# A change to a kernel

A Trainium2 kernel in Tile for eight cores. Each change is traced through the code before it is run; then its result is given, and at the end why.

## The inputs

From the reference program:

~~~python
kernel_name = 'mk_hybrid_d1_jaxref_r4_43a904'
~~~

The reference program's inputs, by name, type and shape, before any split over the cores:

~~~text
L0_attn_a_x: bfloat16 [2, 1024, 512]
L0_attn_a_W_qkv: bfloat16 [1536, 512]
L0_attn_a_b_qkv: bfloat16 [1536]
L0_attn_a_W_out: bfloat16 [512, 512]
L0_attn_a_b_out: bfloat16 [512]
L0_attn_b_w_qkv: bfloat16 [512, 1536]
L0_attn_b_b_qkv: bfloat16 [1536]
L0_attn_b_w_proj: bfloat16 [512, 512]
L0_attn_b_b_proj: bfloat16 [512]
L0_ffn_w_gate: bfloat16 [2048, 512]
L0_ffn_w_up: bfloat16 [2048, 512]
L0_ffn_w_down: bfloat16 [512, 2048]
~~~

## The kernel

This version passes the check below.

~~~python
from concourse import mybir
import concourse.bass as bass
F32 = mybir.dt.float32
BF = mybir.dt.bfloat16
I16 = mybir.dt.int16
AF = mybir.ActivationFunctionType
ALU = mybir.AluOpType
GROUPS = [list(range(8))]
SCALE = 32 ** -0.5
def input_shard_spec():
    return {"L0_attn_a_x": ("core_a", None, None)}
def kernel(tc, ins, outs):
    nc = tc.nc
    out = outs[0]
    x = ins["L0_attn_a_x"]
    PS = bass.MemoryType.PSUM
    pid = nc.partition_id()
    seq = pid // 4
    chunk = pid % 4
    import contextlib
    es = contextlib.ExitStack()
    with es:
        con = es.enter_context(tc.tile_pool(name="con", bufs=1))
        dram = es.enter_context(tc.tile_pool(name="dram", bufs=1, space=bass.MemoryType.DRAM))
        wk = es.enter_context(tc.tile_pool(name="wk", bufs=3))
        mmp = es.enter_context(tc.tile_pool(name="mmp", bufs=3, space=PS))
        sp = es.enter_context(tc.tile_pool(name="sp", bufs=2, space=PS))
        op_ = es.enter_context(tc.tile_pool(name="op", bufs=2, space=PS))
        yp = es.enter_context(tc.tile_pool(name="yp", bufs=1, space=PS))
        ident = con.tile([128, 128], BF, name="ident")
        nc.gpsimd.memset(ident[:], 0.0)
        nc.gpsimd.affine_select(out=ident[:], in_=ident[:], pattern=[[-1, 128]], base=0, channel_multiplier=1,
                                compare_op=ALU.not_equal, fill=1.0)
        half = con.tile([128, 1], F32, name="half")
        nc.gpsimd.memset(half[:], -0.5)
        wide = con.tile([128, 4, 32], F32, name="wide")
        nc.gpsimd.memset(wide[:], -1.0)
        nc.gpsimd.affine_select(out=wide[:], in_=wide[:], pattern=[[32, 4], [1, 32]], base=0, channel_multiplier=-1,
                                compare_op=ALU.is_ge, fill=0.0)
        QB = [con.tile([128, 4, 4, 128], BF, name=f"qb{t}") for t in range(2)]
        NPD = 3
        PD = [[con.tile([128, 4, 128], BF, name=f"pd{n}{b}") for b in range(4)] for n in range(NPD)]
        nc.gpsimd.memset(QB[0][:], 0.0)
        for n in range(NPD):
            for b in range(1, 4):
                nc.gpsimd.memset(PD[n][b][:, :, 0:32 * b], 0.0)
        xs = [con.tile([128, 4, 512], BF, name=f"xs{h}") for h in range(2)]
        for n in range(4):
            (nc.scalar if n % 2 else nc.sync).dma_start(out=xs[0][:, n, :], in_=x[0, 128 * n:128 * n + 128, :])
        ba, bb = ins["L0_attn_a_b_qkv"], ins["L0_attn_b_b_qkv"]
        def bias_pp(src, n, name, eng):
            t = con.tile([128, n], BF, name=name + "b")
            eng.dma_start(out=t[:], in_=src.rearrange("(g p) -> p g", p=128))
            return t, con.tile([128, n], F32, name=name)
        def bias_bc(src, name, eng):
            t = con.tile([128, 512], BF, name=name)
            eng.dma_start(out=t[:], in_=src.rearrange("(o n) -> o n", o=1).broadcast_to([128, 512]))
            return t
        bqk_, bv, bo, wout = {}, {}, {}, {}
        bqk_["a"] = bias_pp(ba[0:1024], 8, "bqka", nc.scalar)
        bv["a"] = bias_bc(ba[1024:1536], "bva", nc.scalar)
        wqa = [con.tile([128, 4, 512], BF, name=f"wqa{i}") for i in range(3)]
        W = ins["L0_attn_a_W_qkv"]
        xob = con.tile([128, 2, 512], BF, name="xob")
        xv = x[0].rearrange("(t b c r) d -> c b r t d", t=2, b=4, c=4)
        nc.sync.dma_start_transpose(out=wqa[1][:], in_=W[512:1024, :])
        nc.sync.dma_start_transpose(out=wqa[0][:], in_=W[0:512, :])
        nc.sync.dma_start(out=xs[1][:], in_=x[0, 512:1024, :].rearrange("(n p) d -> p n d", p=128))
        nc.sync.dma_start_transpose(out=wqa[2][:], in_=W[1024:1536, :])
        for b in range(4):
            nc.scalar.dma_start(out=xob[32 * b:32 * b + 32, :, :], in_=xv[bass.ds(chunk, 1), b].rearrange("c r t d -> (c r) t d"))
        wout["a"] = con.tile([128, 4, 512], BF, name="wouta")
        wout["b"] = con.tile([128, 4, 512], BF, name="woutb")
        nc.sync.dma_start_transpose(out=wout["a"][:], in_=ins["L0_attn_a_W_out"][:, :])
        bo["a"] = bias_bc(ins["L0_attn_a_b_out"][:], "boa", nc.sync)
        bqk_["b"] = bias_pp(bb[0:1024], 8, "bqkb", nc.sync)
        bv["b"] = bias_bc(bb[1024:1536], "bvb", nc.sync)
        bo["b"] = bias_bc(ins["L0_attn_b_b_proj"][:], "bob", nc.sync)
        bqk = {l: v[1] for l, v in bqk_.items()}
        wg = con.tile([128, 4, 2048], BF, name="wg")
        wu = con.tile([128, 4, 2048], BF, name="wu")
        wd = con.tile([128, 16, 512], BF, name="wd")
        nc.sync.dma_start_transpose(out=wg[:], in_=ins["L0_ffn_w_gate"][:, :])
        nc.sync.dma_start_transpose(out=wu[:], in_=ins["L0_ffn_w_up"][:, :])
        nc.sync.dma_start_transpose(out=wd[:], in_=ins["L0_ffn_w_down"][:, :])
        wqb = con.tile([128, 4, 1536], BF, name="wqb")
        nc.sync.dma_start(out=wqb[:], in_=ins["L0_attn_b_w_qkv"].rearrange("(k p) n -> p k n", p=128))
        nc.sync.dma_start(out=wout["b"][:], in_=ins["L0_attn_b_w_proj"].rearrange("(k p) n -> p k n", p=128))
        now = [8000.0]
        def run(gen):
            for _ in gen:
                pass
        def sched(gens):
            ready = [0.0] * len(gens)
            conds = [None] * len(gens)
            live = list(range(len(gens)))
            while live:
                can = [i for i in live if conds[i] is None or conds[i]()]
                go = [i for i in can if ready[i] <= now[0]]
                if not go:
                    now[0] = min(ready[i] for i in can)
                    continue
                i = go[0]
                conds[i] = None
                step = next(gens[i], None)
                if step is None:
                    live.remove(i)
                elif callable(step):
                    conds[i] = step
                elif isinstance(step, tuple):
                    now[0] += step[0]
                    ready[i] = now[0] + step[1]
                else:
                    ready[i] = step
        events = {}
        def when(*names):
            yield lambda: all(n in events for n in names)
            yield max(events[n] for n in names)
        def fire(name, delay=0):
            events[name] = now[0] + delay
            return
            yield
        def layernorm(src, xT, box=None):
            st = wk.tile([128, 6], F32, name="st")
            mv = wk.tile([128, 2], F32, name="mv")
            ve = wk.tile([128, 1], F32, name="ve")
            rs = wk.tile([128, 1], F32, name="rs")
            xn = wk.tile([128, 512], BF, name="xnl", bufs=2)
            nc.vector.bn_stats(st[:], src)
            nc.vector.bn_aggr(mv[:], st[:])
            nc.vector.tensor_scalar(ve[:], mv[:, 1:2], 1e-5, None, op0=ALU.add)
            pw = nc.gpsimd.tensor_tensor(rs[:], ve[:], half[:], op=ALU.pow)
            if box is not None:
                box.append(pw)
            yield 0, 1600
            nc.vector.tensor_scalar(xn[:], src, mv[:, 0:1], rs[:], op0=ALU.subtract, op1=ALU.mult)
            yield 0, 600
            transpose4(xn[:], xT[:], nc.vector)
            yield 264, 600
        def after(cc, ins):
            for sig in cc.barrier_signals:
                tc.add_manual_dep(sig, ins.ins.name, mybir.DependencyInfo(
                    mybir.DependencyClass.NoSync, mybir.DependencyReason.DATA), reason="signal order")
        def transpose4(src, dst, eng):
            pt = mmp.tile([128, 4, 128], BF, name="pt", tag="mm")
            for k in range(4):
                nc.tensor.transpose(pt[:, k, :], src[:, 128 * k:128 * k + 128], ident[:])
            if eng is nc.scalar:
                nc.scalar.copy(dst, pt[:])
            else:
                nc.vector.tensor_copy(dst, pt[:])
        pdn = [0]
        def make_q(l, t, wq, xnT):
            ps = mmp.tile([128, 4, 128], F32, name="psq", tag="mm")
            for g in range(4):
                for k in range(4):
                    nc.tensor.matmul(ps[:, g, :], lhsT=wq(k, g), rhs=xnT(k), start=k == 0, stop=k == 3)
                yield 264, 0
            q = wk.tile([128, 4, 128], BF, name="q", bufs=2)
            nc.vector.tensor_tensor(q[:], ps[:], bqk[l][:, 0:4].unsqueeze(2).to_broadcast([128, 4, 128]), op=ALU.add)
            for j in range(4):
                sl = slice(32 * j, 32 * j + 32)
                nc.vector.tensor_copy(QB[t][sl, :, j, :], q[sl, :, :])
        def nosync(inst, earlier, why):
            tc.add_manual_dep(inst.ins, earlier.ins.name, mybir.DependencyInfo(
                mybir.DependencyClass.NoSync, mybir.DependencyReason.DATA), reason=why)
        def attention(l, t, KT, V, kbs, O, part=None, keep=None, slack=0):
            units = [(g, kb) for g in range(4) for kb in kbs]
            obs, Ps = {}, {}
            opener = [None]
            def scores(u):
                g, kb = u
                b = kb - 4 * t
                s = sp.tile([128, 4, 128], F32, name="s")
                if b < 0:
                    P = wk.tile([128, 4, 128], BF, name="pf", bufs=6)
                    nc.tensor.matmul(s[:], lhsT=KT(g, kb), rhs=QB[t][:, g, :, :], start=True, stop=True)
                    nc.scalar.activation(P[:], s[:], AF.Exp, scale=SCALE)
                else:
                    if b == 0:
                        pdn[0] += 1
                    P = PD[pdn[0] % NPD][b]
                    nc.tensor.matmul(s[:, :, 32 * b:], lhsT=KT(g, kb), rhs=QB[t][:, g, :, 32 * b:], start=True, stop=True)
                    nc.scalar.activation(P[:, :, 32 * b:], s[:, :, 32 * b:], AF.Exp, scale=SCALE)
                    pm = P[:, :, 32 * b:32 * b + 32]
                    nc.vector.tensor_tensor(pm.bitcast(I16), pm.bitcast(I16), mask[:], op=ALU.bitwise_and)
                Ps[u] = P
                return 512 - 128 * max(b, 0)
            def values(u):
                g, kb = u
                gp = g // 2
                if g % 2 == 0 and kb == kbs[0]:
                    obs[gp] = op_.tile([128, 8, 33], F32, name="ob", tag="acc")
                ob, P = obs[gp], Ps.pop(u)
                for j in range(4):
                    h = 4 * g + j
                    first = h % 8 == 0 and kb == kbs[0]
                    mm = nc.tensor.matmul(ob[:, h % 8, :], lhsT=P[:, j, :], rhs=V(kb, h), start=first,
                                          stop=h % 8 == 7 and kb == kbs[-1], skip_group_check=True)
                    if first:
                        opener[0] = mm
                    elif kb == kbs[0]:
                        nosync(mm, opener[0], "bank opener")
                if g % 2 == 0 or kb != kbs[-1]:
                    return
                if keep is not None:
                    nc.vector.tensor_copy(keep[gp][:], ob[:])
                    return
                acc = ob
                if part is not None:
                    acc = part[gp]
                    nc.vector.tensor_tensor(acc[:], acc[:], ob[:], op=ALU.add)
                rc = wk.tile([128, 8], F32, name="rc")
                nc.vector.reciprocal(rc[:], acc[:, :, 32])
                nc.vector.tensor_tensor(O[:, 8 * gp:8 * gp + 8, :], acc[:, :, 0:32],
                                        rc[:].unsqueeze(2).to_broadcast([128, 8, 32]), op=ALU.mult)
            LAG = 4
            for i in range(len(units) + LAG):
                pe = act = 0
                if i < len(units):
                    n = scores(units[i])
                    pe, act = n / 1.95, (n + 61) / 1.2
                else:
                    act = 400
                if i >= LAG:
                    values(units[i - LAG])
                    pe += 100
                yield pe, max(act, 330) - pe + slack
        def proj(l, O, res, dst):
            oT = wk.tile([128, 4, 128], BF, name="oT", bufs=2)
            yield 0, 600
            transpose4(O[:].rearrange("p h d -> p (h d)"), oT[:], nc.vector)
            yield 264, 600
            ps = mmp.tile([128, 512], F32, name="psy", tag="mm")
            for k in range(4):
                nc.tensor.matmul(ps[:], lhsT=oT[:, k, :], rhs=wout[l][:, k, :], start=k == 0, stop=k == 3)
            nc.vector.tensor_tensor(dst, ps[:], res, op=ALU.add)
            yield 1050, 800
        def ffn(xT, x1, dst, lag=2, start=0, dstart=0, before=None, name=None):
            y = None
            pend = []
            yield start
            def down():
                nonlocal y
                p, hh = pend.pop(0)
                if p == 0:
                    y = yp.tile([128, 512], F32, name="y")
                for i in range(2):
                    nc.tensor.matmul(y[:], lhsT=hh[:, i, :], rhs=wd[:, 2 * p + i, :], start=p + i == 0, stop=p == 7 and i == 1)
                    yield 262, 0
            for p in range(8):
                gu = mmp.tile([128, 4, 128], F32, name="gu", tag="mm")
                for w, wt in enumerate((wg, wu)):
                    for i in range(2):
                        for k in range(4):
                            nc.tensor.matmul(gu[:, 2 * w + i, :], lhsT=wt[:, k, 256 * p + 128 * i:256 * p + 128 * i + 128],
                                             rhs=xT[:, k, :], start=k == 0, stop=k == 3)
                        if (w, i) != (1, 1):
                            yield 264, 0
                th = wk.tile([128, 2, 128], F32, name="th")
                nc.scalar.activation(th[:], gu[:, 0:2, :], AF.Tanh, scale=0.5)
                sg = wk.tile([128, 2, 128], F32, name="sg")
                nc.vector.scalar_tensor_tensor(sg[:], th[:], 1.0, gu[:, 0:2, :], op0=ALU.add, op1=ALU.mult)
                hh = wk.tile([128, 2, 128], BF, name="hh", bufs=8)
                nc.vector.tensor_tensor(hh[:], sg[:], gu[:, 2:4, :], op=ALU.mult)
                yield 264, 0
                pend.append((p, hh))
                if len(pend) > lag:
                    if pend[0][0] == 0:
                        yield dstart
                        if before is not None:
                            yield from when(before)
                    yield from down()
            while pend:
                if len(pend) == 1:
                    yield 0, 700
                yield from down()
            nc.vector.scalar_tensor_tensor(dst, y[:], 0.5, x1, op0=ALU.mult, op1=ALU.add)
            if name is not None:
                yield from fire(name)
            yield 0, 800
        def newT(n):
            return con.tile([128, 4, 128], BF, name=f"xT{n}")
        xnT = [con.tile([128, 4, 512], BF, name=f"xnT{h}") for h in range(2)]
        KTa = [con.tile([128, 4, 512], BF, name=f"kta{h}") for h in range(2)]
        Va = [con.tile([128, 4, 528], BF, name=f"va{t}") for t in range(2)]
        X = [con.tile([128, 512], F32, name=f"xres{t}") for t in range(2)]
        RB = [con.tile([128, 512], F32, name=f"rb{t}") for t in range(2)]
        def prep_r(t):
            rb = nc.gpsimd.tensor_tensor(RB[t][:], xob[:, t, :], bo["a"][:], op=ALU.add)
            nosync(rb, norm[1].pw, "after the norm")
        class Norm:
            def __init__(self, t):
                self.t = t
                self.ve = wk.tile([128, 4], F32, name="ve4", bufs=2)
                self.mv = [wk.tile([128, 2], F32, name="mv4", bufs=8) for n in range(4)]
                self.rs = wk.tile([128, 4], F32, name="rs4", bufs=2)
            def stats(self, n):
                st = wk.tile([128, 6], F32, name="st")
                ve, mv = self.ve, self.mv
                nc.vector.bn_stats(st[:], xs[self.t][:, n, :])
                nc.vector.bn_aggr(mv[n][:], st[:])
                nc.vector.tensor_scalar(ve[:, n:n + 1], mv[n][:, 1:2], 1e-5, None, op0=ALU.add)
                if n % 2:
                    self.pw = nc.gpsimd.tensor_tensor(self.rs[:, n - 1:n + 1], ve[:, n - 1:n + 1], half[:].to_broadcast([128, 2]), op=ALU.pow)
            def apply(self, n):
                xn = wk.tile([128, 512], BF, name="xn", bufs=5)
                nc.vector.tensor_scalar(xn[:], xs[self.t][:, n, :], self.mv[n][:, 0:1], self.rs[:, n:n + 1], op0=ALU.subtract, op1=ALU.mult)
                return xn
        def tr_a(t, n, xn):
            transpose4(xn[:], xnT[t][:, :, 128 * n:128 * n + 128], nc.scalar)
        def xo_a(t):
            xo = wk.tile([128, 4, 128], BF, name="xo", bufs=2)
            for k in range(4):
                nc.vector.tensor_copy(xo[:, k, :].rearrange("p (b r) -> p b r", b=4),
                                      xnT[t][:, k, :].rearrange("p (b c r) -> p b c r", b=4, c=4)[:, :, bass.ds(chunk, 1), :].rearrange("p b c r -> p b (c r)"))
            return xo
        def k_a(t, eng):
            for g in range(4):
                ps = mmp.tile([128, 512], F32, name="psk", tag="mm")
                for k in range(4):
                    nc.tensor.matmul(ps[:], lhsT=wqa[1][:, k, 128 * g:128 * g + 128], rhs=xnT[t][:, k, :], start=k == 0, stop=k == 3)
                    if k < 3:
                        yield 262, 0
                if eng is nc.scalar:
                    nc.scalar.activation(KTa[t][:, g, :], ps[:], AF.Identity, bias=bqk["a"][:, 4 + g:5 + g])
                else:
                    nc.vector.tensor_scalar(KTa[t][:, g, :], ps[:], bqk["a"][:, 4 + g:5 + g], None, op0=ALU.add)
                yield 262, 0
        def v_a(t):
            for n in range(4):
                ps = mmp.tile([128, 512], F32, name="psv", tag="mm")
                for k in range(4):
                    nc.tensor.matmul(ps[:], lhsT=xnT[t][:, k, 128 * n:128 * n + 128], rhs=wqa[2][:, k, :], start=k == 0, stop=k == 3)
                    if k < 3:
                        yield 262, 0
                nc.vector.tensor_tensor(Va[t][:, n, :].rearrange("p (h d) -> p h d", d=33)[:, :, 0:32], ps[:].rearrange("p (h d) -> p h d", d=32),
                                        bv["a"][:].rearrange("p (h d) -> p h d", d=32), op=ALU.add)
                yield 262, 0
        def q_a(t, xo):
            return make_q("a", t, lambda k, g: wqa[0][:, k, 128 * g:128 * g + 128], lambda k: xo[:, k, :])
        KTf = lambda g, kb: KTa[kb // 4][:, g, 128 * (kb % 4):128 * (kb % 4) + 128]
        Vf = lambda kb, h: Va[kb // 4][:, kb % 4, 33 * h:33 * h + 33]
        KVd = [dram.tile([8, 128, 1040], BF, name=f"kvd{t}") for t in range(2)]
        Vb = Va
        ktr = [None, None]
        def kv_b(t, xT, box):
            kv = wk.tile([128, 1040], BF, name="kv", bufs=2)
            nc.gpsimd.memset(kv[:, 512:].rearrange("p (h d) -> p h d", d=33)[:, :, 32:33], 1.0)
            ps = mmp.tile([128, 4, 128], F32, name="psk2", tag="mm")
            for g in range(4):
                for k in range(4):
                    nc.tensor.matmul(ps[:, g, :], lhsT=wqb[:, k, 512 + 128 * g:640 + 128 * g], rhs=xT[:, k, :], start=k == 0, stop=k == 3)
                if g < 3:
                    yield 264, 0
            nc.vector.tensor_tensor(kv[:, 0:512].rearrange("p (g c) -> p g c", g=4), ps[:],
                                    bqk["b"][:, 4:8].unsqueeze(2).to_broadcast([128, 4, 128]), op=ALU.add)
            yield 264, 0
            ps = mmp.tile([128, 512], F32, name="psv2", tag="mm")
            for k in range(4):
                nc.tensor.matmul(ps[:], lhsT=xT[:, k, :], rhs=wqb[:, k, 1024:1536], start=k == 0, stop=k == 3)
                if k < 3:
                    yield 262, 0
            nc.vector.tensor_tensor(kv[:, 512:].rearrange("p (h d) -> p h d", d=33)[:, :, 0:32], ps[:].rearrange("p (h d) -> p h d", d=32),
                                    bv["b"][:].rearrange("p (h d) -> p h d", d=32), op=ALU.add)
            with tc.collective(replica_groups=GROUPS, shared_outs=[KVd[t][:]], sems=1) as cc:
                after(cc, box[0])
                inc = cc.remote_dma_broadcast_einops(KVd[t][:], kv[:], remote_sem=cc.sems[0], repeat="R p f -> S R p f")
                cc.wait_inc(cc.sems[0], inc, acquire=[KVd[t][:]])
            rb = nc.gpsimd.tensor_tensor(RB[t][:], X[t][:], bo["b"][:], op=ALU.add)
            nosync(rb, box[0], "after the norm")
            yield from fire(f"sent{t}")
            yield 262, 0
            yield from make_q("b", t, lambda k, g: wqb[:, k, 128 * g:128 * g + 128], lambda k: xT[:, k, :])
        def recv(t):
            src = KVd[t][bass.ds(seq * 4, 4), :, :]
            ktr[t] = wk.tile([128, 4, 512], BF, name="ktr", bufs=2)
            nc.sync.dma_start(out=ktr[t][:], in_=src[:, :, 0:512].rearrange("i p f -> p i f"))
            for i in range(4):
                nc.sync.dma_start(out=Vb[t][32 * i:32 * i + 32, :, :],
                                  in_=KVd[t][bass.ds(seq * 4 + i, 1), :, 512:].rearrange("o (b r) f -> r (o b) f", r=32))
        def sort_k(t):
            nc.vector.tensor_copy(KTa[t][:].rearrange("p g (b i r) -> p i (g b) r", i=4, r=32), ktr[t][:].rearrange("p i (n r) -> p i n r", r=32))
        def final(t, xT, box, **kw):
            yo = wk.tile([128, 512], BF, name="yo", bufs=2)
            yield from ffn(xT, X[t][:], yo[:], **kw)
            ya = wk.tile([128, 8, 512], BF, name="ya", bufs=1)
            part = [slice(64 * h, 64 * h + 64) for h in range(2)]
            with tc.collective(replica_groups=GROUPS, shared_outs=[ya[:]], sems=2) as cc:
                after(cc, box[0])
                inc = [cc.remote_dma_broadcast_einops(ya[p], yo[p], remote_sem=cc.sems[h], repeat="R p f -> S p R f") for h, p in enumerate(part)]
                for h, p in enumerate(part):
                    cc.wait_inc(cc.sems[h], inc[h], acquire=[ya[p]])
            ov = out[:, :, :].rearrange("s (t b c r) d -> t b r s c d", t=2, b=4, c=4)
            for b in range(4):
                for s in range(2):
                    eng = nc.scalar if t and s else nc.sync
                    eng.dma_start(out=ov[t, b, :, s], in_=ya[32 * b:32 * b + 32, 4 * s:4 * s + 4, :])
        def newO():
            return wk.tile([128, 16, 32], BF, name="O", bufs=2)
        from itertools import chain
        with tc.manual_schedule(engines={mybir.EngineType.PE, mybir.EngineType.Activation, mybir.EngineType.DVE}):
            warm = mmp.tile([128, 512], F32, name="warm", tag="mm")
            for _ in range(14):
                nc.tensor.matmul(warm[:], lhsT=ident[:], rhs=QB[0][:, 0, :, :], start=True, stop=True)
            norm = [Norm(t) for t in range(2)]
            xn = []
            for n in range(3):
                norm[0].stats(n)
            for n in range(4):
                if n == 2:
                    norm[0].stats(3)
                xn.append(norm[0].apply(n))
            for t in range(2):
                m = nc.gpsimd.memset(Va[t][:].rearrange("p n (h d) -> p n h d", d=33)[:, :, :, 32:33], 1.0)
                nosync(m, norm[0].pw, "after the norm")
            m = nc.gpsimd.memset(QB[1][:], 0.0)
            nosync(m, norm[0].pw, "after the norm")
            for n in range(4):
                tr_a(0, n, xn[n])
            nc.vector.tensor_copy(bqk["a"][:], bqk_["a"][0][:])
            widei = con.tile([128, 4, 32], I16, name="widei")
            nc.vector.tensor_copy(widei[:], wide[:])
            mask = con.tile([128, 4, 32], I16, name="mask")
            for h in range(4):
                nc.vector.tensor_copy(mask[:, h, :], widei[:, bass.ds(chunk, 1), :].rearrange("p o r -> p (o r)"))
            run(k_a(0, nc.scalar))
            xo = xo_a(0)
            for n in range(4):
                norm[1].stats(n)
            def first():
                yield from q_a(0, xo)
                xn = [norm[1].apply(n) for n in range(4)]
                prep_r(0)
                prep_r(1)
                fill = v_a(0)
                for n in range(4):
                    for _ in range(4):
                        yield next(fill)
                    tr_a(1, n, xn[n])
                    yield 264, 0
                yield from fill
                nc.vector.tensor_copy(bqk["b"][:], bqk_["b"][0][:])
                yield from fire("v0")
                yield from k_a(1, nc.scalar)
                yield from q_a(1, xo_a(1))
                yield from v_a(1)
                yield from fire("v1")
            xT = {n: newT(n) for n in ("a0", "a1", "b0", "b1")}
            xT["f0"], xT["f1"] = xT["a0"], xT["a1"]
            box = {n: [] for n in xT}
            Op = [wk.tile([128, 8, 33], F32, name=f"op{gp}", bufs=1) for gp in range(2)]
            def att_a0():
                yield from when("v0")
                O = newO()
                yield from attention("a", 0, KTf, Vf, range(4), O)
                yield from fire("atta0")
                yield from proj("a", O, RB[0][:], X[0][:])
                yield from layernorm(X[0][:], xT["a0"])
                yield from fire("a0")
            def att_a1():
                yield from when("v1", "atta0")
                O = newO()
                yield from attention("a", 1, KTf, Vf, range(8), O, slack=90)
                yield from fire("atta1")
                yield from proj("a", O, RB[1][:], X[1][:])
                yield from layernorm(X[1][:], xT["a1"])
                yield from fire("a1")
            def ffn_a0():
                yield from when("a0")
                yield from ffn(xT["a0"], X[0][:], X[0][:], lag=6, start=31000, dstart=39000, name="y0")
                yield from layernorm(X[0][:], xT["b0"], box["b0"])
                yield from kv_b(0, xT["b0"], box["b0"])
            def ffn_a1():
                yield from when("a1")
                yield from ffn(xT["a1"], X[1][:], X[1][:], before="y0", name="y1")
                yield from layernorm(X[1][:], xT["b1"], box["b1"])
                yield from kv_b(1, xT["b1"], box["b1"])
                yield from fire("q1")
            def att_b0():
                yield from when("sent0", "atta1")
                recv(0)
                yield from fire("kv0", max(4000, events["sent0"] + 13000 - now[0]))
                yield from when("kv0")
                sort_k(0)
                O = newO()
                yield 0, 700
                yield from attention("b", 0, KTf, Vf, range(4), O)
                yield from fire("attb0")
                yield from proj("b", O, RB[0][:], X[0][:])
                yield from layernorm(X[0][:], xT["f0"], box["f0"])
                yield from fire("f0")
            def att_b1():
                yield from when("attb0", "q1")
                yield from attention("b", 1, KTf, Vf, range(4), None, keep=Op)
                yield from when("sent1")
                recv(1)
                yield from fire("kv1", max(4000, events["sent1"] + 13000 - now[0]))
                yield from when("kv1")
                sort_k(1)
                O = newO()
                yield 0, 700
                yield from attention("b", 1, KTf, Vf, range(4, 8), O, part=Op)
                yield from proj("b", O, RB[1][:], X[1][:])
                yield from layernorm(X[1][:], xT["f1"], box["f1"])
                yield from fire("f1")
            def ffn_b0():
                yield from when("f0", "y1")
                yield from final(0, xT["f0"], box["f0"], name="z0")
            def ffn_b1():
                yield from when("f1")
                yield from final(1, xT["f1"], box["f1"], before="z0")
            sched([att_a0(), first(), att_a1(), ffn_a0(), ffn_a1(), att_b0(), att_b1(), ffn_b0(), ffn_b1()])
~~~

## The check

Each version is built for the chip and then run in the instruction-level simulator with its race detector on. The run must end, and the outputs must be finite and agree with the reference within bounds. A version can fail by a data race, a semaphore race, a deadlock, NaN or inf, wrong values, a read of memory that it has not written, or a refusal by the build. The simulator fills memory that was never written with NaN and refuses most reads of bytes that still belong to an earlier tile. Tile gives a tile its slot at its first write; tiles of one tag take their slots in the order in which the code first writes them, while other ready work may be reordered; a deadlock over slots is found when the kernel is built.

## Change 1, to the kernel above

~~~diff
--- before.py
+++ after.py
@@ -56,9 +56,8 @@
             t = con.tile([128, 512], BF, name=name)
             eng.dma_start(out=t[:], in_=src.rearrange("(o n) -> o n", o=1).broadcast_to([128, 512]))
             return t
-        bqk_, bv, bo, wout = {}, {}, {}, {}
-        bqk_["a"] = bias_pp(ba[0:1024], 8, "bqka", nc.scalar)
-        bv["a"] = bias_bc(ba[1024:1536], "bva", nc.scalar)
+        bqk_, bo, wout = {}, {}, {}
+        bqk_["a"] = bias_pp(ba[:], 12, "bqka", nc.scalar)
         wqa = [con.tile([128, 4, 512], BF, name=f"wqa{i}") for i in range(3)]
         W = ins["L0_attn_a_W_qkv"]
         xob = con.tile([128, 2, 512], BF, name="xob")
@@ -73,8 +72,7 @@
         wout["b"] = con.tile([128, 4, 512], BF, name="woutb")
         nc.sync.dma_start_transpose(out=wout["a"][:], in_=ins["L0_attn_a_W_out"][:, :])
         bo["a"] = bias_bc(ins["L0_attn_a_b_out"][:], "boa", nc.sync)
-        bqk_["b"] = bias_pp(bb[0:1024], 8, "bqkb", nc.sync)
-        bv["b"] = bias_bc(bb[1024:1536], "bvb", nc.sync)
+        bqk_["b"] = bias_pp(bb[:], 12, "bqkb", nc.sync)
         bo["b"] = bias_bc(ins["L0_attn_b_b_proj"][:], "bob", nc.sync)
         bqk = {l: v[1] for l, v in bqk_.items()}
         wg = con.tile([128, 4, 2048], BF, name="wg")
@@ -221,7 +219,7 @@
                     n = scores(units[i])
                     pe, act = n / 1.95, (n + 61) / 1.2
                 else:
-                    act = 400
+                    act = 150
                 if i >= LAG:
                     values(units[i - LAG])
                     pe += 100
@@ -286,8 +284,20 @@
         Va = [con.tile([128, 4, 528], BF, name=f"va{t}") for t in range(2)]
         X = [con.tile([128, 512], F32, name=f"xres{t}") for t in range(2)]
         RB = [con.tile([128, 512], F32, name=f"rb{t}") for t in range(2)]
+        boe = {l: con.tile([128, 512], F32, name="boe" + l) for l in "ab"}
+        def out_bias(l):
+            bvr = wk.tile([128, 4, 128], BF, name="bvr", bufs=1)
+            nc.vector.tensor_copy(bvr[:], bqk_[l][0][:, 8:12].unsqueeze(2).to_broadcast([128, 4, 128]))
+            yield 0, 700
+            ps = mmp.tile([128, 512], F32, name="psb", tag="mm")
+            for k in range(4):
+                nc.tensor.matmul(ps[:], lhsT=bvr[:, k, :], rhs=wout[l][:, k, :], start=k == 0, stop=k == 3)
+                if k < 3:
+                    yield 262, 0
+            nc.vector.tensor_tensor(boe[l][:], ps[:], bo[l][:], op=ALU.add)
+            yield 262, 0
         def prep_r(t):
-            rb = nc.gpsimd.tensor_tensor(RB[t][:], xob[:, t, :], bo["a"][:], op=ALU.add)
+            rb = nc.gpsimd.tensor_tensor(RB[t][:], xob[:, t, :], boe["a"][:], op=ALU.add)
             nosync(rb, norm[1].pw, "after the norm")
         class Norm:
             def __init__(self, t):
@@ -307,8 +317,8 @@
                 xn = wk.tile([128, 512], BF, name="xn", bufs=5)
                 nc.vector.tensor_scalar(xn[:], xs[self.t][:, n, :], self.mv[n][:, 0:1], self.rs[:, n:n + 1], op0=ALU.subtract, op1=ALU.mult)
                 return xn
-        def tr_a(t, n, xn):
-            transpose4(xn[:], xnT[t][:, :, 128 * n:128 * n + 128], nc.scalar)
+        def tr_a(t, n, xn, eng):
+            transpose4(xn[:], xnT[t][:, :, 128 * n:128 * n + 128], eng)
         def xo_a(t):
             xo = wk.tile([128, 4, 128], BF, name="xo", bufs=2)
             for k in range(4):
@@ -334,8 +344,7 @@
                     nc.tensor.matmul(ps[:], lhsT=xnT[t][:, k, 128 * n:128 * n + 128], rhs=wqa[2][:, k, :], start=k == 0, stop=k == 3)
                     if k < 3:
                         yield 262, 0
-                nc.vector.tensor_tensor(Va[t][:, n, :].rearrange("p (h d) -> p h d", d=33)[:, :, 0:32], ps[:].rearrange("p (h d) -> p h d", d=32),
-                                        bv["a"][:].rearrange("p (h d) -> p h d", d=32), op=ALU.add)
+                nc.scalar.copy(Va[t][:, n, :].rearrange("p (h d) -> p h d", d=33)[:, :, 0:32], ps[:].rearrange("p (h d) -> p h d", d=32))
                 yield 262, 0
         def q_a(t, xo):
             return make_q("a", t, lambda k, g: wqa[0][:, k, 128 * g:128 * g + 128], lambda k: xo[:, k, :])
@@ -361,13 +370,12 @@
                 nc.tensor.matmul(ps[:], lhsT=xT[:, k, :], rhs=wqb[:, k, 1024:1536], start=k == 0, stop=k == 3)
                 if k < 3:
                     yield 262, 0
-            nc.vector.tensor_tensor(kv[:, 512:].rearrange("p (h d) -> p h d", d=33)[:, :, 0:32], ps[:].rearrange("p (h d) -> p h d", d=32),
-                                    bv["b"][:].rearrange("p (h d) -> p h d", d=32), op=ALU.add)
+            nc.scalar.copy(kv[:, 512:].rearrange("p (h d) -> p h d", d=33)[:, :, 0:32], ps[:].rearrange("p (h d) -> p h d", d=32))
             with tc.collective(replica_groups=GROUPS, shared_outs=[KVd[t][:]], sems=1) as cc:
                 after(cc, box[0])
                 inc = cc.remote_dma_broadcast_einops(KVd[t][:], kv[:], remote_sem=cc.sems[0], repeat="R p f -> S R p f")
                 cc.wait_inc(cc.sems[0], inc, acquire=[KVd[t][:]])
-            rb = nc.gpsimd.tensor_tensor(RB[t][:], X[t][:], bo["b"][:], op=ALU.add)
+            rb = nc.gpsimd.tensor_tensor(RB[t][:], X[t][:], boe["b"][:], op=ALU.add)
             nosync(rb, box[0], "after the norm")
             yield from fire(f"sent{t}")
             yield 262, 0
@@ -401,15 +409,13 @@
         from itertools import chain
         with tc.manual_schedule(engines={mybir.EngineType.PE, mybir.EngineType.Activation, mybir.EngineType.DVE}):
             warm = mmp.tile([128, 512], F32, name="warm", tag="mm")
-            for _ in range(14):
+            for _ in range(7):
                 nc.tensor.matmul(warm[:], lhsT=ident[:], rhs=QB[0][:, 0, :, :], start=True, stop=True)
             norm = [Norm(t) for t in range(2)]
             xn = []
-            for n in range(3):
+            for n in range(4):
                 norm[0].stats(n)
             for n in range(4):
-                if n == 2:
-                    norm[0].stats(3)
                 xn.append(norm[0].apply(n))
             for t in range(2):
                 m = nc.gpsimd.memset(Va[t][:].rearrange("p n (h d) -> p n h d", d=33)[:, :, :, 32:33], 1.0)
@@ -417,7 +423,7 @@
             m = nc.gpsimd.memset(QB[1][:], 0.0)
             nosync(m, norm[0].pw, "after the norm")
             for n in range(4):
-                tr_a(0, n, xn[n])
+                tr_a(0, n, xn[n], nc.vector if n == 2 else nc.scalar)
             nc.vector.tensor_copy(bqk["a"][:], bqk_["a"][0][:])
             widei = con.tile([128, 4, 32], I16, name="widei")
             nc.vector.tensor_copy(widei[:], wide[:])
@@ -431,19 +437,20 @@
             def first():
                 yield from q_a(0, xo)
                 xn = [norm[1].apply(n) for n in range(4)]
-                prep_r(0)
-                prep_r(1)
                 fill = v_a(0)
                 for n in range(4):
                     for _ in range(4):
                         yield next(fill)
-                    tr_a(1, n, xn[n])
+                    tr_a(1, n, xn[n], nc.vector)
                     yield 264, 0
                 yield from fill
-                nc.vector.tensor_copy(bqk["b"][:], bqk_["b"][0][:])
                 yield from fire("v0")
+                xo1 = xo_a(1)
                 yield from k_a(1, nc.scalar)
-                yield from q_a(1, xo_a(1))
+                yield from out_bias("a")
+                prep_r(0)
+                prep_r(1)
+                yield from q_a(1, xo1)
                 yield from v_a(1)
                 yield from fire("v1")
             xT = {n: newT(n) for n in ("a0", "a1", "b0", "b1")}
@@ -473,6 +480,8 @@
                 yield from kv_b(0, xT["b0"], box["b0"])
             def ffn_a1():
                 yield from when("a1")
+                nc.vector.tensor_copy(bqk["b"][:], bqk_["b"][0][:])
+                yield from out_bias("b")
                 yield from ffn(xT["a1"], X[1][:], X[1][:], before="y0", name="y1")
                 yield from layernorm(X[1][:], xT["b1"], box["b1"])
                 yield from kv_b(1, xT["b1"], box["b1"])
~~~

### Trace

1. The diff, hunk by hunk.
 - `bqk_` tiles grow from 8 to 12 columns; the `bv` tiles go.
 - Tail `act` goes from 400 to 150.
 - New `boe` (F32 [128,512], two), tile `bvr`, PSUM tile `psb` on tag "mm"; `prep_r` reads `boe["a"]`.
 - `tr_a` takes an engine.
 - `v_a` and `kv_b` evacuate V by `nc.scalar.copy`; `RB[t]` in `kv_b` reads `boe["b"]`.
 - 7 warm matmuls; four `stats(n)` before `apply`.
 - `first()` moves `prep_r` and `xo_a(1)`.
 - `bqk["b"]` copy and `out_bias("b")` go to `ffn_a1`.

2. Is the arithmetic still right? P(V+bv)/sum(P) equals PV/sum(P) + bv, so bv can be folded through the projection. `"(g p) -> p g"` puts bv[128k+p] in column 8+k, and `bvr[:, k, :]` repeats it over 128 columns. `lhsT=bvr[:, k, :], rhs=wout[l][:, k, :]` therefore yields bv·Wout on every row, with the same k split as `oT` in `proj`. The values agree.

3. Operand legality. `bvr` and `wout` are BF; `psb` is [128,512] F32, 2 KiB, one bank. The DVE add has one PSUM input. `nc.scalar.copy` reads PSUM and writes BF to SBUF. GpSimd reads only SBUF (`xob`, `X`, `boe`); the Trainium skill's PSUM page bars it from PSUM alone. All are legal.

4. "mm" has three slots. `psb` stays open across yields, but each generator has at most one open "mm" tile at a yield, and `out_bias` replaces no second one. With `ffn_a0` and `ffn_a1` open, the third slot serves the atomic transposes and `psy`. No slot cycle shows.

5. Question: does `proj` in `att_a0` read `RB[0]` before `prep_r(0)` is issued, now that "v0" fires first? `sched` must be run. `now` starts at 8000; `first` spends 4×264 on q, then 4×(4×262+264), so "v0" fires at 14304. `att_a0` has index 0, `first` index 1, and they alternate: #0 costs 262.6, then one 262 step. Only #3 has a gap (264.4) that lets two steps in. The 16 `k_a` steps end with the one after #13. After #14, at 22156, `out_bias` yields `0, 700`; its four 262 steps start at 22856 and end at 24204, between tail steps of `max(150, 330)`. At 24204 `proj` yields `0, 600`, and `first` issues `prep_r(0)` and `prep_r(1)` in that gap. The read of `RB[0]` comes two `att_a0` steps later, at 26048. The `0, 600` yield closes this one.

6. The same question for "b": who writes `bqk["b"]` and `boe["b"]` before `kv_b(0)` reads them? The writers are in `ffn_a1` after `when("a1")`; the reader is in `ffn_a0`. No `when` names `out_bias("b")`, so the clock decides. Continuing: `v_a(1)` ends at 30766, "v1" fires at 31030, "a0" at 31860. `att_a1` has 36 attention steps; `ffn_a0` fills the gaps. The first yields of 264 come at 32124 and 32388.

7. The middle. Steps 4 to 31 of `att_a1` have gaps 205, 164, 189 and 254, so each admits one `ffn_a0` step. After step 31, at about 49934, `ffn_a0` has done 34 of its 48 steps (32 of gate/up, 16 of down). The four tail steps have gap 320 and admit two each. "atta1" fires at about 52430 with 42 steps done. Then:
 - `ffn_a0` does 43 to 45; `att_a1` transposes, ready at 54080.
 - `ffn_a0` does 46 and yields `0, 700`, ready at 54442.
 - `att_a1` projects, 1050, now 55130, ready at 55930.
 - `ffn_a0` does 47 and 48; "y0" fires at 55654; ready at 56454.
 - Both layernorms run: `att_a1` from 55930, `ffn_a0` from 56454.

8. The last part. `att_a1` yields 1600, 600, then 264 and 600, and fires "a1" at about 58994. `ffn_a1` resumes there: it copies `bqk["b"]`, copies `bvr`, and yields `0, 700`, ready at 59694. `ffn_a0` becomes ready at 59518 and enters `kv_b(0)`. The K add reading `bqk["b"]` is thus issued after its copy, by roughly half a microsecond of entry margin. That name is covered.

9. `boe["b"]` is not. `kv_b` yields `264, 0` and `262, 0` only, so `ready[3] = now` after every step, and `i = go[0]` picks index 3 (`ffn_a0`) over index 4 (`ffn_a1`) each time. From 59518 the steps run 59782, 60046, 60310, 60574, 60836, 61098, 61360; the next issues the V copy, the collective and `nc.gpsimd.tensor_tensor(RB[t][:], X[t][:], boe["b"][:], ...)`. At that point `out_bias("b")` has issued only the `bvr` copy. Its four matmuls and `nc.vector.tensor_tensor(boe[l][:], ...)` have not been issued.

10. Could rounding reverse this? `ffn_a1` needs 700 plus four slices of 262 before 59518, or idle time inside `kv_b`, which has none. It is short by more than 1.2 µs, far beyond the rounding.

11. Could Tile order the read after the later write? Dependencies follow the order in which accesses are traced, so the later write is ordered behind the read instead. `nosync(rb, box[0], ...)` names only the norm's pow. The `con` tile `boeb` has no earlier writer at all.

12. Remaining places. The moved `xo_a(1)` follows all transposes of half 1. `kv_b(1)` follows `out_bias("b")` in the same generator. The tile sums shrink by the two BF `bv` tiles and grow by two F32 tiles and 1 KiB of `bvr`, about 3 KiB per partition; the full total was not formed.

13. Weighing: the read of `boe["b"]` in `kv_b(0)` before its first write is fixed by the issue order, hence certain on every schedule. NaN in `RB[0]` would only be its consequence. The forecast is a failure as a read of memory never written.

Verdict before the run: it reads memory that it has not written, or goes out of bounds (chance of passing: 5 in 100).

### Result

The version was refused by the build.

~~~text
ValueError: Not enough space for pool "wk" with 56.96875 kb per partition, max_allocated=0 in MemoryType.SB. There was 54.125 kb per partition left
Pool allocated at kernel.py:31
~~~

## Trying a fix

The build finds 54.125 kb per partition left for pool "wk", which needs 56.96875 kb: 2.84375 kb too much. The two F32 `boe` tiles take 4 KiB of `con` where the dropped `bv` tiles gave back 2 KiB, and `bvr` adds 1 KiB to `wk`. The `boe` line sets the refusal off. Folding the bias in place into `bo[l]` needs no new tile and returns 4 KiB, more than shrinking `bvr` could. Behind it stands the fault of step 9: `kv_b(0)` uses the folded bias before `out_bias("b")` is issued, which in place would silently give wrong values. The reader must wait for an event fired after the fold. `proj` in `att_a0` likewise relies on the clock for `prep_r(0)`, so it gets an event too.

~~~diff
--- before.py
+++ after.py
@@ -285,5 +285,4 @@
         X = [con.tile([128, 512], F32, name=f"xres{t}") for t in range(2)]
         RB = [con.tile([128, 512], F32, name=f"rb{t}") for t in range(2)]
-        boe = {l: con.tile([128, 512], F32, name="boe" + l) for l in "ab"}
         def out_bias(l):
             bvr = wk.tile([128, 4, 128], BF, name="bvr", bufs=1)
@@ -295,8 +294,8 @@
                 if k < 3:
                     yield 262, 0
-            nc.vector.tensor_tensor(boe[l][:], ps[:], bo[l][:], op=ALU.add)
+            nc.vector.tensor_tensor(bo[l][:], ps[:], bo[l][:], op=ALU.add)
             yield 262, 0
         def prep_r(t):
-            rb = nc.gpsimd.tensor_tensor(RB[t][:], xob[:, t, :], boe["a"][:], op=ALU.add)
+            rb = nc.gpsimd.tensor_tensor(RB[t][:], xob[:, t, :], bo["a"][:], op=ALU.add)
             nosync(rb, norm[1].pw, "after the norm")
         class Norm:
@@ -376,5 +375,5 @@
                 inc = cc.remote_dma_broadcast_einops(KVd[t][:], kv[:], remote_sem=cc.sems[0], repeat="R p f -> S R p f")
                 cc.wait_inc(cc.sems[0], inc, acquire=[KVd[t][:]])
-            rb = nc.gpsimd.tensor_tensor(RB[t][:], X[t][:], boe["b"][:], op=ALU.add)
+            rb = nc.gpsimd.tensor_tensor(RB[t][:], X[t][:], bo["b"][:], op=ALU.add)
             nosync(rb, box[0], "after the norm")
             yield from fire(f"sent{t}")
@@ -451,4 +450,5 @@
                 prep_r(0)
                 prep_r(1)
+                yield from fire("resa")
                 yield from q_a(1, xo1)
                 yield from v_a(1)
@@ -463,4 +463,5 @@
                 yield from attention("a", 0, KTf, Vf, range(4), O)
                 yield from fire("atta0")
+                yield from when("resa")
                 yield from proj("a", O, RB[0][:], X[0][:])
                 yield from layernorm(X[0][:], xT["a0"])
@@ -478,4 +479,5 @@
                 yield from ffn(xT["a0"], X[0][:], X[0][:], lag=6, start=31000, dstart=39000, name="y0")
                 yield from layernorm(X[0][:], xT["b0"], box["b0"])
+                yield from when("biasb")
                 yield from kv_b(0, xT["b0"], box["b0"])
             def ffn_a1():
@@ -483,4 +485,5 @@
                 nc.vector.tensor_copy(bqk["b"][:], bqk_["b"][0][:])
                 yield from out_bias("b")
+                yield from fire("biasb")
                 yield from ffn(xT["a1"], X[1][:], X[1][:], before="y0", name="y1")
                 yield from layernorm(X[1][:], xT["b1"], box["b1"])
~~~

Removing `boe` raises the room from 54.125 to 58.125 kb against 56.96875 kb. The events put each fold before its readers in issue order. Neither wait can close a cycle: `first` waits for nothing, and `ffn_a1` reaches its fold after "a1", which does not need `kv_b(0)`; no waiting generator holds an "mm" slot. The new risks are the rounding of the summed bias to BF, small beside the other BF operands, and a changed interleaving of slots. A pass is likely. Chance of passing: 87 in 100.

The patched version passed the check.

The run confirms that the pools fit and that the patched kernel gives right values in the simulator; it was not run on a chip. The patch cures the overflow and orders the fold for "b" ahead of `kv_b(0)`. It gives up the F32 folded bias, now rounded to BF in `bo[l]`. The "resa" wait guards an order that step 5 found already held by the clock; no run tested it, or "biasb", alone.

## Why change 1 failed

An SBUF pool must fit in what the earlier open pools leave, each slot rounded to 32 bytes per partition; the message itself applies that rule. The Trainium skill's SBUF page gives about 208 KiB usable. By the message, 54.125 kb (55424 bytes) are left beside the 157408 bytes of `con`, so the two pools have 212832 bytes, and before the change only 224 of them were spare. The change added 3136: besides the tiles already counted, each 12-column F32 bias tile rounds from 32 to 64 bytes.

On a chip. The build refuses this version, so no program exists and nothing reaches a chip.

The trace in hindsight. Step 12 stopped short: "about 3 KiB per partition; the full total was not formed." The growth was nearly right (the bias rounding was missed), but it was never set against the room left. Every shape, tag and `bufs` of `con` and `wk` is printed. Adding them gives 157408 + 58336 = 215744 bytes against about 208 KiB (212992), an overflow visible before any run.

Step 13 then ranked a read-order fault first, although a refusal by the build comes before any read.

Steps 9 and 11, on `boe["b"]`, hold up on recount. Only step 10's figure is off: `out_bias` issues its add after three slices of 262, not four, so at 60480 at the earliest, and the shortfall against 59518 is about 0.96 µs, not more than 1.2; its conclusion stands. That fault was not run, since the build stopped first. The patched version does not have it: `ffn_a1` fires "biasb" after the fold, and `ffn_a0` has `yield from when("biasb")` ahead of `kv_b`.

To carry over. When a change adds persistent or own-tag SBUF tiles to a kernel that already fills most of the partition, add up every pool in bytes, slots times rounded size, and compare with the usable total; a net growth of 3 KiB can be decisive.
